# A change to a kernel

A Trainium2 kernel in raw Bass. Each change is traced through the code before it is run; then its result is given, and at the end why.

## The inputs

From the reference program:

~~~python
kernel_name = 'mk_hybrid_d1_jaxref_r8_99d317'
~~~

The reference program's inputs, by name, type and shape:

~~~text
L0_attn_a_x: float32 [16, 512, 128]
L0_attn_a_qkv_w: float32 [128, 384]
L0_attn_a_qkv_b: float32 [384]
L0_attn_a_out_w: float32 [128, 128]
L0_attn_a_out_b: float32 [128]
L0_attn_b_W_in: float32 [512, 128]
L0_attn_b_W_x: float32 [40, 256]
L0_attn_b_W_dt: float32 [256, 8]
L0_attn_b_b_dt: float32 [256]
L0_attn_b_A_log: float32 [256, 16]
L0_attn_b_W_bc: float32 [32, 256]
L0_attn_b_W_zy: float32 [256, 256]
L0_attn_b_W_mix: float32 [256, 256]
L0_attn_b_D: float32 [256]
L0_attn_b_ln_gamma: float32 [256]
L0_attn_b_ln_beta: float32 [256]
L0_attn_b_W_out: float32 [128, 256]
L0_ffn_router_w: float32 [8, 128]
L0_ffn_gate_w: float32 [8, 128, 256]
L0_ffn_gate_b: float32 [8, 256]
L0_ffn_up_w: float32 [8, 128, 256]
L0_ffn_up_b: float32 [8, 256]
L0_ffn_down_w: float32 [8, 256, 128]
L0_ffn_down_b: float32 [8, 128]
~~~

## The kernel

This version passes the check below. Parts that the changes do not touch are left out, as marked.

~~~python
from contextlib import ExitStack
import numpy as np
import concourse.bass as bass
from concourse import mybir
P = 128
F32 = mybir.dt.float32
U32 = mybir.dt.uint32
ALU = mybir.AluOpType
ACT = mybir.ActivationFunctionType
AX = mybir.AxisListType.X
B, T, DM = 16, 512, 128
TB = T // P
NH, HD = 16, 8
HG = 4
SCALE = HD ** -0.5
NE, DF = 8, 256
FB = DF // P
DI, NS, DR = 256, 16, 8
DB = DI // P
GC = 8
NG = DI // GC
NR = 32 // GC
ITERS, STEP, EPS = 8, 0.99, 1e-5
TH = T // 2
HB = TH // P
RING = (0, 1, 2, 4)
NHID, NPROD = 8, 8
LAG = 2
ORDER = [16 * h + NR * q + r for h in range(DB) for r in range(NR) for q in range(4)]
class Place:
    def __init__(self, seq, section, turn=0):
        self.seq, self.section, self.turn = seq, section, turn
class Signal:
    def __init__(self, sem, before, turn, behind, unit=1):
        self.sem, self.n, self.unit = sem, (before, turn, behind), unit
        self.seen = [0, 0, 0]
        self.total = before + ITERS * turn + behind
    def up(self, at):
        self.seen[at.section] += 1
        return self.unit
    def count(self, at, k):
        before, turn, _ = self.n
        skipped = (0, before, before + ITERS * turn)[at.section]
        value = at.seq * (self.total * self.unit) + (skipped + k) * self.unit
        return value + at.turn * (turn * self.unit) if at.section == 1 else value
    def last(self, at):
        return self.count(at, self.seen[at.section])
def hybrid_kernel(nc, t, out):
    with ExitStack() as ctx:
        sems = []
        def sb(name, shape, dt=F32):
            return ctx.enter_context(nc.sbuf_tensor(name, shape, dt))
        def signal(name, before=0, turn=0, behind=0, unit=1):
            s = Signal(ctx.enter_context(nc.semaphore(name)), before, turn, behind, unit)
            sems.append((name, s))
            return s
        ps = ctx.enter_context(nc.psum_tensor("ps", [P, 8, 512], F32))
        WEIGHTS = {
# ... lines 59 to 70 left out
        ident = w["ident"]
        eps = sb("eps", [P, 1])
        held = sb("held", [P, 32])
        gamma_s = sb("gamma_s", [P, DB])
        beta_s = sb("beta_s", [P, DB])
        decay = sb("decay", [P, NG])
        mix_y = sb("mix_y", [P, DB, DI])
        hend = sb("hend", [P, NG])
        mix_xd = sb("mix_xd", [P, DB, DI])
        mix_yd = sb("mix_yd", [P, DB, DI])
        x_in = sb("x_in", [P, TB, DM])
        x_res = sb("x_res", [P, TB, DM])
        x_out = sb("x_out", [P, TB, DM])
        xn = sb("xn", [P, TB, DM])
        xnT = sb("xnT", [P, T])
        stats = sb("stats", [P, TB, 6])
        meanvar = sb("meanvar", [P, TB, 2])
        std = sb("std", [P, TB])
        rstd = sb("rstd", [P, TB])
        nmr = sb("nmr", [P, TB])
# ... lines 91 to 93 left out
        def piece(n):
            at, used[0] = used[0], used[0] + n
            assert used[0] <= NG * T
            return region[:, at:at + n]
        work = sb("work", [P, (NHID + NPROD) * TH])
# ... lines 99 to 103 left out
        scr = third[:, 6144:10240]
        def ring(at, n):
            return work[:, at * T:(at + n) * T].rearrange("p (k t) -> p k t", t=T)
        kmask = piece(NH * T).rearrange("p (h t) -> p h t", h=NH)
# ... lines 108 to 114 left out
        QT = scr[:, 3584:4096]
        KT = work[:, 4 * T:5 * T]
# ... lines 117 to 122 left out
        rt = sb("rt", [P, 8, TB, NE])
        top = sb("top", [P, TB, 8])
        topi = sb("topi", [P, TB, 8], U32)
        topf = sb("topf", [P, TB, 8])
        rs = sb("rs", [P, 4, TB])
        cT = sb("cT", [NE, T])
        gs = ring(0, 2)
        hid = ring(2, 4).rearrange("p (e f) t -> p e f t", f=FB)
        acc = sb("acc", [P, TB, DM])
        xT = sb("xT", [P, DB, T])
        yT = sb("yT", [P, DB, T + 1])
        dtlow = sb("dtlow", [DR + 1, T])
        delta = sb("delta", [P, TB, DI])
        sp = [scr[:, 1024 * k:1024 * (k + 1)] for k in range(4)]
        bcs = sb("bcs", [P, HB, 2, NS])
        bcq = sb("bcq", [P, HB, 2, NS])
        b_norm = sb("b_norm", [P, HB, NS])
        c_norm = sb("c_norm", [P, HB, NS, GC])
# ... lines 141 to 152 left out
        loaded = ctx.enter_context(nc.semaphore("loaded"))
        prepared = ctx.enter_context(nc.semaphore("prepared"))
        prep_a = ctx.enter_context(nc.semaphore("prep_a"))
        prepared_v = ctx.enter_context(nc.semaphore("prepared_v"))
# ... lines 157 to 161 left out
        vchain = signal("vchain", 109, 16, 20)
        class Norm:
            def __init__(self, name, *n):
                self.var = signal(name + "_var", *n)
                self.std = signal(name + "_std", *n)
                self.xn = signal(name + "_xn", *n)
                self.turned = signal(name + "_turned", *n)
                self.xnT = signal(name + "_xnT", *n)
# ... lines 170 to 205 left out
        summed = signal("summed", NE, 0, NE)
        xT_done = signal("xT_done", 1)
        xT_copied = signal("xT_copied", 1)
        dt_done = signal("dt_done", 1)
        dt_copied = signal("dt_copied", 1)
        dl_done = signal("dl_done", 1)
        dl_copied = signal("dl_copied", 1)
        dl_neg = signal("dl_neg", 1)
        dl_exp = signal("dl_exp", 1)
        dl_w = signal("dl_w", 1)
        dl_ln = signal("dl_ln", 1)
        dl_ready = signal("dl_ready", 1)
        expanded = signal("expanded", 1)
# ... lines 219 to 252 left out
        bank = lambda n: ps[:, n, :]
        blocks = lambda n: ps[:, n, :].rearrange("p (b c) -> p b c", b=TB)
        wide = ps[:, 5:7, :].rearrange("p k c -> p (k c)").rearrange("p (b c) -> p b c", b=TB)
        du_groups = lambda tb: du[:, tb, :].rearrange("p (g c) -> p g c", c=GC)
        half5 = ps[:, 5, :].rearrange("p (b c) -> p b c", b=HB)
        half6 = ps[:, 6, :].rearrange("p (b c) -> p b c", b=HB)
# ... lines 259 to 261 left out
        def _(eng):
# ... lines 263 to 265 left out
            for name in WEIGHTS:
                eng.dma_start(w[name][:], t[name]).then_inc(loaded, 16)
            eng.dma_start(w_dt[0:DR, :], t["w_dt"]).then_inc(loaded, 16)
            eng.dma_start(w_dt[DR:DR + 1, :], t["b_dt"]).then_inc(loaded, 16)
            eng.dma_start(down_b[:], t["down_b"]).then_inc(stored.sem, 16)
            def load_experts():
                for dst, name in ((gate_w, "gate_w"), (up_w, "up_w"), (down_w, "down_w")):
                    eng.dma_start(dst, t[name]).then_inc(experts_loaded.sem, 16)
# ... lines 274 to 291 left out
        def _(eng):
            def turn_norm(at, n, dst):
                eng.wait_ge(n.xn.sem, n.xn.count(at, 1))
                for tb in range(TB):
                    mm = eng.transpose(dst[:, tb, :], xn[:, tb, :], ident[:])
                mm.then_inc(n.turned.sem, n.turned.up(at))
# ... lines 298 to 310 left out
                def score(u):
                    h, qb = divmod(u, TB)
                    if qb == 0:
                        eng.wait_ge(kmasked.sem, kmasked.count(at, h + 1))
                    if u == 0:
                        eng.wait_ge(qt_copied.sem, qt_copied.count(at, 1))
                    if u >= 3:
                        eng.wait_ge(exped.sem, exped.count(at, u - 2))
                    mm = eng.matmul(bank(u % 3), QT[:, qb * P:(qb + 1) * P], kmask[:, h, :],
                                    start=True, stop=True)
                    mm.then_inc(scored.sem, scored.up(at))
                def turn(u):
                    h, qb = divmod(u, TB)
                    eng.wait_ge(exped.sem, exped.count(at, u + 1))
                    if qb == 0 and h > 0:
                        eng.wait_ge(p_copied_v.sem, p_copied_v.count(at, h))
                        eng.wait_ge(p_copied_a.sem, p_copied_a.count(at, h))
                    for kb in range(TB):
                        mm = eng.transpose(ps[:, 3 + kb, qb * P:(qb + 1) * P],
                                           probs[:, u % 4, kb * P:(kb + 1) * P], ident[:])
                    if qb == TB - 1:
                        mm.then_inc(p_turned.sem, p_turned.up(at))
# ... lines 333 to 345 left out
                def turn_out(c):
                    eng.wait_ge(o_copied.sem, o_copied.count(at, c + 1))
                    for tb in range(TB):
                        mm = eng.transpose(blocks(7)[:, tb, :], oT[:, tb * P:(tb + 1) * P], ident[:])
                    mm.then_inc(o_turned.sem, o_turned.up(at))
# ... lines 351 to 377 left out
                def into(u):
                    e, f = divmod(u, FB)
                    if u >= 2:
                        eng.wait_ge(silued.sem, silued.count(at, u - 1))
                    mm = eng.matmul(bank(u % 2), gate_w[:, e, f * P:(f + 1) * P], xnT[:],
                                    start=True, stop=True)
                    mm.then_inc(gated.sem, gated.up(at))
                    if u >= 2:
                        eng.wait_ge(hidden.sem, hidden.count(at, u - 1))
                    mm = eng.matmul(bank(2 + u % 2), up_w[:, e, f * P:(f + 1) * P], xnT[:],
                                    start=True, stop=True)
                    mm.then_inc(upped.sem, upped.up(at))
                def down(e):
                    eng.wait_ge(hidden.sem, hidden.count(at, FB * (e + 1)))
                    if e >= 2:
                        eng.wait_ge(summed.sem, summed.count(at, e - 1))
                    for tb in range(TB):
                        for f in range(FB):
                            mm = eng.matmul(blocks(6 + e % 2)[:, tb, :],
                                            hid[:, e % 2, f, tb * P:(tb + 1) * P],
                                            down_w[:, e, f, :], start=(tb == 0 and f == 0),
                                            stop=(tb == TB - 1 and f == FB - 1))
                    mm.then_inc(downed.sem, downed.up(at))
# ... lines 401 to 418 left out
            def ssm_inputs(at):
# ... lines 420 to 429 left out
                mm.then_inc(dt_done.sem, dt_done.up(at))
                eng.wait_ge(dt_copied.sem, dt_copied.count(at, 1))
                for tb in range(TB):
                    mm = eng.matmul(wide[:, tb, :], dtlow[:, tb * P:(tb + 1) * P], w_dt[:],
                                    start=(tb % 2 == 0), stop=(tb % 2 == 1))
                mm.then_inc(dl_done.sem, dl_done.up(at))
                eng.wait_ge(dl_ready.sem, dl_ready.count(at, 1))
                eng.wait_ge(expanded.sem, expanded.count(at, 1))
                for g in range(NG):
                    if g >= 4:
                        eng.wait_ge(da_ready.sem, da_ready.count(at, g - 3))
                    for tb in range(TB):
                        mm = eng.transpose(blocks(RING[g % 4])[:, tb, :], group(tb // HB, tb % HB, g),
                                           ident[:])
                    mm.then_inc(dl_rep.sem, dl_rep.up(at))
            def group(hf, tb, g):
                return scan_in[:, hf, tb, g].rearrange("p n c -> p (n c)")
            def tokens(hf, tb, shift=1):
                at = (hf * HB + tb) * P + shift
                return slice(at, at + P)
            def front_x(at, hf, kf):
                for tb in range(HB):
                    for h in range(DB):
                        eng.matmul(ps[:, 7, tb * 32:(tb + 1) * 32], xT[:, h, tokens(hf, tb, 0)],
                                   w["w_x"][:, h, DR:DR + 2 * NS], start=(tb == 0 and h == 0),
                                   stop=False)
                for tb in range(HB):
                    for h in range(DB):
                        eng.matmul(half6[:, tb, :], xT[:, h, tokens(hf, tb, 0)], w["w_mix"][:, h, :],
                                   start=(tb == 0 and h == 0), stop=False)
            def front_y(at, hf, kf):
                eng.wait_ge(y_ready.sem, y_ready.count(at, kf + 1 if at.section else 1))
                for tb in range(HB):
                    for h in range(DB):
                        mm = eng.matmul(ps[:, 7, tb * 32:(tb + 1) * 32], yT[:, h, tokens(hf, tb, 0)],
                                        w["w_bc"][:, h, :], start=False,
                                        stop=(tb == HB - 1 and h == DB - 1))
                mm.then_inc(bc_done.sem, bc_done.up(at))
                for tb in range(HB):
                    for h in range(DB):
                        mm = eng.matmul(half6[:, tb, :], yT[:, h, tokens(hf, tb)], mix_y[:, h, :],
                                        start=False, stop=(tb == HB - 1 and h == DB - 1))
                mm.then_inc(u_done.sem, u_done.up(at))
            def front_c(at, hf, kf):
                eng.wait_ge(c_ready.sem, c_ready.count(at, kf + 1))
                for tb in range(HB):
                    mm = eng.transpose(ps[:, 7, TH + tb * P:TH + (tb + 1) * P],
                                       c_norm[:, tb].rearrange("p n c -> p (n c)"), ident[:])
                mm.then_inc(c_rep.sem, c_rep.up(at))
            def back_d(at, hf):
                for tb in range(HB):
                    for h in range(DB):
                        eng.matmul(half5[:, tb, :], xT[:, h, tokens(hf, tb, 0)], mix_xd[:, h, :],
                                   start=(tb == 0 and h == 0), stop=False)
                    for h in range(DB):
                        eng.matmul(half5[:, tb, :], yT[:, h, tokens(hf, tb)], mix_yd[:, h, :],
                                   start=False, stop=False)
            def back_z(at, hf, kb):
                eng.wait_ge(ysc_copied.sem, ysc_copied.count(at, kb + 1))
                for tb in range(HB):
                    for h in range(DB):
                        mm = eng.matmul(half5[:, tb, h * P:(h + 1) * P],
                                        yscT[:, h, tb * P:(tb + 1) * P], ident[:], start=False,
                                        stop=(tb == HB - 1 and h == DB - 1))
                mm.then_inc(z_done.sem, z_done.up(at))
            def back_v(at, hf, kb):
                eng.wait_ge(v_done.sem, v_done.count(at, kb + 1))
                for h in range(DB):
                    for tb in range(HB):
                        mm = eng.transpose(ps[:, 5, h * TH + tb * P:h * TH + (tb + 1) * P],
                                           vn[:, tb, h * P:(h + 1) * P], ident[:])
                mm.then_inc(vt_done.sem, vt_done.up(at))
            def sum_states(at, ks, k):
                eng.wait_ge(prod_done.sem, prod_done.count(at, NG // 2 * ks + 2 * k + 2))
                for s in range(4 * k, 4 * k + 4):
                    g = ORDER[s]
                    q, r, h = (g // NR) % 4, g % NR, g // 16
                    mm = eng.matmul(ps[32 * q:32 * q + 32, 3, h * TH:(h + 1) * TH],
                                    w["sel"][:, r, :], prod[:, s % NPROD, :],
                                    start=(r == 0), stop=(r == NR - 1))
                mm.then_inc(nsummed.sem, nsummed.up(at))
            def scan_unit(at, hf, ks, filled, kb, kf):
                other = 1 - hf
                follows = kb is not None
                for p in range(NG // 2):
# ... lines 515 to 525 left out
                    if follows and p < LAG:
                        sum_states(at, ks - 1, NG // 4 - LAG + p)
                    if p == 5 and follows:
                        eng.wait_ge(ysc_copied.sem, ysc_copied.count(at, ks + 1))
                    if p >= 5 and p % 2 == 1:
                        sum_states(at, ks, (p - 5) // 2)
                    if p == 2 and kf is not None:
                        front_x(at, other, kf)
                    if p == 3 and follows:
                        back_z(at, other, kb)
                    if p == 6 and follows:
                        back_v(at, other, kb)
                    if p == (8 if follows else 3) and kf is not None:
                        front_y(at, other, kf)
                    if p == (11 if follows else 6) and kf is not None:
                        front_c(at, other, kf)
                    if p == 14:
                        if kf is None:
                            eng.wait_ge(y_ready.sem, y_ready.count(at, 1))
                        back_d(at, hf)
                if kf is None:
                    for k in range(NG // 4 - LAG, NG // 4):
                        sum_states(at, ks, k)
            def ssm_output(at):
                eng.wait_ge(y_ready.sem, y_ready.count(at, 2))
                for e in range(DB):
                    eng.matmul(bank(e), w["w_in"][:, DI + e * P:DI + (e + 1) * P], xnT[:],
                               start=True, stop=False)
                    for h in range(DB):
                        mm = eng.matmul(bank(e), w["w_zy"][:, h, e * P:(e + 1) * P], yT[:, h, 0:T],
                                        start=False, stop=(h == DB - 1))
                mm.then_inc(z2_done.sem, z2_done.up(at))
                eng.wait_ge(gy_done.sem, gy_done.count(at, 1))
                for tb in range(TB):
                    for h in range(DB):
                        mm = eng.matmul(blocks(2)[:, tb, :], gy[:, h, tb * P:(tb + 1) * P],
                                        w["w_out"][:, h, :], start=(tb == 0 and h == 0),
                                        stop=(tb == TB - 1 and h == DB - 1))
                mm.then_inc(o2_done.sem, o2_done.up(at))
# ... lines 565 to 587 left out
        def _(eng):
            def root(at, n):
                eng.wait_ge(n.var.sem, n.var.count(at, 1))
                eng.activation(std[:], meanvar[:, :, 1], ACT.Sqrt, bias=eps[:]).then_inc(n.std.sem, n.std.up(at))
                eng.wait_ge(n.turned.sem, n.turned.count(at, 1))
                eng.activation(xnT[:], bank(4), ACT.Copy).then_inc(n.xnT.sem, n.xnT.up(at))
            def attention(at):
                root(at, n_att)
                eng.wait_ge(qk_turned.sem, qk_turned.count(at, 1))
                eng.activation(KT, bank(6), ACT.Copy).then_inc(kt_copied.sem, kt_copied.up(at))
                eng.activation(QT, bank(5), ACT.Copy).then_inc(qt_copied.sem, qt_copied.up(at))
                def exp(u):
                    eng.wait_ge(maxed.sem, maxed.count(at, u + 1))
                    if u >= 4 and u % TB == 0:
                        eng.wait_ge(p_turned.sem, p_turned.count(at, u // TB))
                    eng.activation(probs[:, u % 4, :], bank(u % 3), ACT.Exp,
                                                bias=nbias[:, u % 8:u % 8 + 1], scale=SCALE).then_inc(exped.sem, exped.up(at))
                def copy(h):
                    eng.wait_ge(p_turned.sem, p_turned.count(at, h + 1))
                    if h >= HG and h % HG == 0:
                        eng.wait_ge(pv_done.sem, pv_done.count(at, h // HG))
                    for kb in (2, 3):
                        ins = eng.activation(probsT[:, h % HG, kb, :], bank(3 + kb), ACT.Copy)
                    ins.then_inc(p_copied_a.sem, p_copied_a.up(at))
                def copy_out(c):
                    eng.wait_ge(pv_done.sem, pv_done.count(at, c + 1))
                    eng.activation(oT, bank(7), ACT.Copy).then_inc(o_copied.sem, o_copied.up(at))
                units = NH * TB
                for u in range(units + 8):
# ... lines 617 to 622 left out
                eng.wait_ge(a_turned.sem, a_turned.count(at, 1))
                eng.activation(attnT, bank(7), ACT.Copy).then_inc(a_copied.sem, a_copied.up(at))
            def mixture(at):
                root(at, n_moe)
                eng.wait_ge(r_shift.sem, r_shift.count(at, 1))
                eng.activation(rt[:, 1], rt[:, 0], ACT.Exp).then_inc(r_exp.sem, r_exp.up(at))
                def silu(u):
                    e, f = divmod(u, FB)
                    eng.wait_ge(gated.sem, gated.count(at, u + 1))
                    if u >= 2:
                        eng.wait_ge(hidden.sem, hidden.count(at, u - 1))
                    eng.activation(gs[:, u % 2, :], bank(u % 2), ACT.Silu,
                                                 bias=w["gate_b"][:, e, f:f + 1]).then_inc(silued.sem, silued.up(at))
                for u in range(4):
                    silu(u)
                eng.wait_ge(c_turned.sem, c_turned.count(at, 1))
                eng.activation(cT[:], ps[0:NE, 5, :], ACT.Copy).then_inc(comb_copied.sem, comb_copied.up(at))
                for u in range(4, NE * FB):
                    silu(u)
            def ssm_inputs(at):
                root(at, n_ssm)
                eng.wait_ge(xT_done.sem, xT_done.count(at, 1))
                eng.activation(
                    xT[:].rearrange("p h t -> p (h t)"),
                    ps[:, 5:7, :].rearrange("p h t -> p (h t)"), ACT.Copy).then_inc(xT_copied.sem, xT_copied.up(at))
                eng.wait_ge(dt_done.sem, dt_done.count(at, 1))
                eng.activation(dtlow[0:DR, :], ps[0:DR, 4, :], ACT.Copy).then_inc(dt_copied.sem, dt_copied.up(at))
                eng.wait_ge(dl_done.sem, dl_done.count(at, 1))
                eng.activation(
                    sp[0], ps[:, 5:7, :].rearrange("p h t -> p (h t)"), ACT.Copy).then_inc(dl_copied.sem, dl_copied.up(at))
                eng.wait_ge(dl_neg.sem, dl_neg.count(at, 1))
                eng.activation(sp[1], sp[1], ACT.Exp).then_inc(dl_exp.sem, dl_exp.up(at))
                eng.wait_ge(dl_w.sem, dl_w.count(at, 1))
                eng.activation(sp[3], sp[2], ACT.Ln).then_inc(dl_ln.sem, dl_ln.up(at))
                for g in range(NG):
                    eng.wait_ge(dl_rep.sem, dl_rep.count(at, g + 1))
                    eng.activation(da[:, g, :], bank(RING[g % 4]), ACT.Exp,
                                                   scale=decay[:, g:g + 1]).then_inc(da_ready.sem, da_ready.up(at))
            def front(at, hf, kf):
                eng.wait_ge(ss_done.sem, ss_done.count(at, kf + 1))
                eng.activation(nrm[:], ss[:], ACT.Sqrt).then_inc(nrm_done.sem, nrm_done.up(at))
                eng.wait_ge(c_rep.sem, c_rep.count(at, kf + 1))
                eng.activation(crep[:, hf, :], ps[:, 7, TH:T], ACT.Copy).then_inc(c_copied.sem, c_copied.up(at))
                eng.wait_ge(du_done.sem, du_done.count(at, kf + 1))
                eng.wait_ge(b_ready.sem, b_ready.count(at, kf + 1))
                for n in range(NS):
                    ins = eng.activation(scan_in[:, hf, 0, :, n, :], du_groups(0), ACT.Copy,
                                         scale=b_norm[:, 0, n:n + 1])
                ins.then_inc(filled_a.sem, filled_a.up(at))
            def back(at, hf, kb, last):
# ... lines 673 to 679 left out
                eng.activation(yscT[:].rearrange("p h t -> p (h t)"), bank(3),
                                                 ACT.Copy).then_inc(ysc_copied.sem, ysc_copied.up(at))
                eng.wait_ge(zvar.sem, zvar.count(at, kb + 1))
                eng.activation(std[:, 0:HB], meanvar[:, 0:HB, 1], ACT.Sqrt, bias=eps[:]).then_inc(zstd.sem, zstd.up(at))
# ... lines 684 to 694 left out
            def ssm_output(at):
                eng.wait_ge(z2_done.sem, z2_done.count(at, 1))
                eng.activation(gz.rearrange("p h t -> p (h t)"),
                                              ps[:, 0:2, :].rearrange("p h t -> p (h t)"), ACT.Silu).then_inc(z2_silu.sem, z2_silu.up(at))
            eng.wait_ge(loaded, 16 * n_loads)
            eng.activation(decay[:], w["a_log"][:], ACT.Exp).then_inc(prep_a, 1)
# ... lines 701 to 719 left out
        def _(eng):
            def hold(eng):
                holds.append(len(holds))
                eng.memset(held[:, holds[-1]:holds[-1] + 1], 0.0)
            holds = []
            def moments(at, src, done, nb=TB):
                for tb in range(nb):
                    ins = eng.bn_stats(stats[:, tb, :], src[:, tb, :])
                ins.then_inc(vchain.sem, vchain.up(at))
                eng.wait_ge(vchain.sem, vchain.last(at))
                hold(eng)
                for tb in range(nb):
                    ins = eng.bn_aggr(meanvar[:, tb, :], stats[:, tb, :])
                ins.then_inc(done.sem, done.up(at))
            def norm(at, n, src):
                moments(at, src, n.var)
                eng.wait_ge(n.std.sem, n.std.count(at, 1))
                eng.reciprocal(rstd[:], std[:]).then_inc(vchain.sem, vchain.up(at))
                eng.wait_ge(vchain.sem, vchain.last(at))
                for tb in range(TB):
                    ins = eng.tensor_scalar(xn[:, tb, :], src[:, tb, :], meanvar[:, tb, 0:1],
                                            rstd[:, tb:tb + 1], ALU.subtract, ALU.mult)
                ins.then_inc(n.xn.sem, n.xn.up(at))
# ... lines 743 to 776 left out
                def rowmax(u):
                    eng.wait_ge(scored.sem, scored.count(at, u + 1))
                    eng.tensor_reduce(smax[:, u % 8:u % 8 + 1], bank(u % 3), AX, ALU.max).then_inc(vchain.sem, vchain.up(at))
                    eng.wait_ge(vchain.sem, vchain.last(at))
                    eng.tensor_scalar(nbias[:, u % 8:u % 8 + 1], smax[:, u % 8:u % 8 + 1],
                                                   -SCALE, None, ALU.mult).then_inc(maxed.sem, maxed.up(at))
                def copy(h):
                    eng.wait_ge(p_turned.sem, p_turned.count(at, h + 1))
                    if h >= HG and h % HG == 0:
                        eng.wait_ge(pv_done.sem, pv_done.count(at, h // HG))
                    for kb in (0, 1):
                        ins = eng.tensor_copy(probsT[:, h % HG, kb, :], bank(3 + kb))
                    ins.then_inc(p_copied_v.sem, p_copied_v.up(at))
                def normalise(c):
                    eng.wait_ge(o_turned.sem, o_turned.count(at, c + 1))
                    o = blocks(7).rearrange("p b (j r) -> p b j r", r=32)
                    eng.reciprocal(rsum[:], o[:, :, :, HD]).then_inc(vchain.sem, vchain.up(at))
                    eng.wait_ge(vchain.sem, vchain.last(at))
                    dst = attn[:, :, c * HG * HD:(c + 1) * HG * HD].rearrange("p b (j r) -> p b j r", r=HD)
                    eng.tensor_tensor(
                        dst, o[:, :, :, 0:HD],
                        rsum[:].rearrange("p b (j o) -> p b j o", o=1).broadcast_to([P, TB, HG, HD]),
                        ALU.mult).then_inc(o_normed.sem, o_normed.up(at))
# ... lines 800 to 809 left out
            def mixture(at, dst, ready):
# ... lines 811 to 821 left out
                eng.wait_ge(vchain.sem, vchain.last(at))
                eng.tensor_tensor(rt[:, 2], rt[:, 1], per_token(rs[:, 2]), ALU.mult).then_inc(vchain.sem, vchain.up(at))
                eng.wait_ge(vchain.sem, vchain.last(at))
                hold(eng)
# ... lines 826 to 838 left out
                eng.tensor_tensor(
                    rt[:, 4], numbers, topf[:, :, 1:2].broadcast_to([P, TB, NE]), ALU.is_equal).then_inc(vchain.sem, vchain.up(at))
                eng.wait_ge(vchain.sem, vchain.last(at))
                eng.tensor_tensor(rt[:, 5], rt[:, 3], rt[:, 4], ALU.add).then_inc(vchain.sem, vchain.up(at))
                eng.wait_ge(vchain.sem, vchain.last(at))
                eng.tensor_tensor(rt[:, 6], rt[:, 5], rt[:, 2], ALU.mult).then_inc(vchain.sem, vchain.up(at))
                eng.wait_ge(vchain.sem, vchain.last(at))
                eng.tensor_reduce(rs[:, 3], rt[:, 6], AX, ALU.add).then_inc(vchain.sem, vchain.up(at))
                eng.wait_ge(vchain.sem, vchain.last(at))
                eng.tensor_scalar(rs[:, 1], rs[:, 3], 1e-9, None, ALU.add).then_inc(vchain.sem, vchain.up(at))
                eng.wait_ge(vchain.sem, vchain.last(at))
                eng.reciprocal(rs[:, 2], rs[:, 1]).then_inc(vchain.sem, vchain.up(at))
                eng.wait_ge(vchain.sem, vchain.last(at))
                eng.tensor_tensor(rt[:, 7], rt[:, 6], per_token(rs[:, 2]), ALU.mult).then_inc(r_comb.sem, r_comb.up(at))
                def hide(u):
                    e, f = divmod(u, FB)
                    eng.wait_ge(upped.sem, upped.count(at, u + 1))
                    eng.wait_ge(silued.sem, silued.count(at, u + 1))
                    if e >= 2 and f == 0:
                        eng.wait_ge(downed.sem, downed.count(at, e - 1))
                    eng.scalar_tensor_tensor(
                        out=hid[:, e % 2, f, :], in0=bank(2 + u % 2), scalar=w["up_b"][:, e, f:f + 1],
                        in1=gs[:, u % 2, :], op0=ALU.add, op1=ALU.mult).then_inc(hidden.sem, hidden.up(at))
                def add_expert(e):
                    eng.wait_ge(downed.sem, downed.count(at, e + 1))
                    to = dst if e == NE - 1 else acc
                    for tb in range(TB):
                        ins = eng.scalar_tensor_tensor(
                            out=to[:, tb, :], in0=blocks(6 + e % 2)[:, tb, :],
                            scalar=rt[:, 7, tb, e:e + 1], in1=acc[:, tb, :], op0=ALU.mult, op1=ALU.add)
                    ins.then_inc(summed.sem, summed.up(at))
                    if e == NE - 1:
                        return ins
                    eng.wait_ge(summed.sem, summed.count(at, e + 1))
                for u in range(4):
                    hide(u)
                eng.wait_ge(biased.sem, biased.count(at, 1))
                eng.tensor_tensor(acc[:], blocks(4), x_res[:], ALU.add).then_inc(vchain.sem, vchain.up(at))
                eng.wait_ge(vchain.sem, vchain.last(at))
                for e in range(NE):
                    if e == NE - 1 and ready is not None:
                        eng.wait_ge(stored.sem, stored.count(at, 1))
                    add_expert(e)
                    if e < NE - 2:
# ... lines 883 to 887 left out
            def ssm_inputs(at):
                norm(at, n_ssm, x_res)
                eng.wait_ge(dl_copied.sem, dl_copied.count(at, 1))
                eng.scalar_tensor_tensor(out=sp[1], in0=sp[0], scalar=-1.0, in1=sp[0],
                                                       op0=ALU.mult, op1=ALU.min).then_inc(dl_neg.sem, dl_neg.up(at))
                eng.wait_ge(dl_exp.sem, dl_exp.count(at, 1))
                eng.tensor_scalar(sp[2], sp[1], 1.0, None, ALU.add).then_inc(dl_w.sem, dl_w.up(at))
                eng.wait_ge(dl_w.sem, dl_w.count(at, 1))
                eng.scalar_tensor_tensor(out=sp[1], in0=sp[2], scalar=-1.0, in1=sp[1],
                                                          op0=ALU.add, op1=ALU.subtract).then_inc(vchain.sem, vchain.up(at))
                eng.wait_ge(vchain.sem, vchain.last(at))
                eng.wait_ge(dl_ln.sem, dl_ln.count(at, 1))
                eng.reciprocal(sp[2], sp[2]).then_inc(vchain.sem, vchain.up(at))
                eng.wait_ge(vchain.sem, vchain.last(at))
                eng.tensor_tensor(sp[1], sp[1], sp[2], ALU.mult).then_inc(vchain.sem, vchain.up(at))
                eng.wait_ge(vchain.sem, vchain.last(at))
                eng.tensor_tensor(sp[3], sp[3], sp[1], ALU.subtract).then_inc(vchain.sem, vchain.up(at))
                eng.wait_ge(vchain.sem, vchain.last(at))
                eng.scalar_tensor_tensor(
                    out=delta[:].rearrange("p b c -> p (b c)"), in0=sp[0], scalar=0.0, in1=sp[3],
                    op0=ALU.max, op1=ALU.add).then_inc(dl_ready.sem, dl_ready.up(at))
                eng.wait_ge(dl_ready.sem, dl_ready.count(at, 1))
                eng.memset(yT[:], 0.0).then_inc(y_ready.sem, y_ready.up(at))
                for tb in range(TB):
                    ins = eng.tensor_copy(
                        scan_in[:, tb // HB, tb % HB],
                        delta[:, tb, :].rearrange("p (g o c) -> p g o c", o=1, c=GC).broadcast_to([P, NG, NS, GC]))
                ins.then_inc(expanded.sem, expanded.up(at))
            def front_bc(at, hf, kf):
                eng.wait_ge(bc_done.sem, bc_done.count(at, kf + 1))
                eng.tensor_copy(bcs[:].rearrange("p b k n -> p (b k n)"),
                                                 ps[:, 7, 0:HB * 2 * NS]).then_inc(vchain.sem, vchain.up(at))
                eng.wait_ge(vchain.sem, vchain.last(at))
                eng.tensor_tensor(bcq[:], bcs[:], bcs[:], ALU.mult).then_inc(vchain.sem, vchain.up(at))
                eng.wait_ge(vchain.sem, vchain.last(at))
                eng.tensor_reduce(ss[:], bcq[:].rearrange("p b k n -> p (b k) n"),
                                                 AX, ALU.add).then_inc(ss_done.sem, ss_done.up(at))
            def front_norm(at, hf, kf):
                eng.wait_ge(nrm_done.sem, nrm_done.count(at, kf + 1))
                eng.tensor_scalar(rn[:], nrm[:], EPS, None, ALU.max).then_inc(vchain.sem, vchain.up(at))
                eng.wait_ge(vchain.sem, vchain.last(at))
                eng.reciprocal(rn[:], rn[:]).then_inc(vchain.sem, vchain.up(at))
                eng.wait_ge(vchain.sem, vchain.last(at))
                r = rn[:].rearrange("p (b k) -> p k b", k=2)
                eng.tensor_tensor(
                    c_norm[:], bcs[:, :, 1, :].rearrange("p b (n o) -> p b n o", o=1).broadcast_to([P, HB, NS, GC]),
                    r[:, 1].rearrange("p (b o q) -> p b o q", o=1, q=1).broadcast_to([P, HB, NS, GC]),
                    ALU.mult).then_inc(c_ready.sem, c_ready.up(at))
                eng.tensor_tensor(
                    b_norm[:], bcs[:, :, 0, :],
                    r[:, 0].rearrange("p (b o) -> p b o", o=1).broadcast_to([P, HB, NS]), ALU.mult).then_inc(b_ready.sem, b_ready.up(at))
            def front_du(at, hf, kf):
                eng.wait_ge(u_done.sem, u_done.count(at, kf + 1))
                eng.tensor_tensor(du[:], half6, delta[:, hf * HB:(hf + 1) * HB, :],
                                                 ALU.mult).then_inc(du_done.sem, du_done.up(at))
            def fill(at, hf, kf, ns):
                if ns[0] == 0:
                    eng.wait_ge(du_done.sem, du_done.count(at, kf + 1))
                    eng.wait_ge(b_ready.sem, b_ready.count(at, kf + 1))
                for n in ns:
                    ins = eng.tensor_scalar(scan_in[:, hf, 1, :, n, :], du_groups(1),
                                            b_norm[:, 1, n:n + 1], None, ALU.mult)
                if ns[-1] == NS - 1:
                    ins.then_inc(filled_v.sem, filled_v.up(at))
            def back_var(at, hf, kb):
                eng.wait_ge(z_done.sem, z_done.count(at, kb + 1))
                moments(at, half5, zvar, HB)
            def back_norm(at, hf, kb):
                eng.wait_ge(zstd.sem, zstd.count(at, kb + 1))
                eng.reciprocal(rstd[:, 0:HB], std[:, 0:HB]).then_inc(vchain.sem, vchain.up(at))
                eng.wait_ge(vchain.sem, vchain.last(at))
                eng.scalar_tensor_tensor(
                    out=nmr[:, 0:HB], in0=meanvar[:, 0:HB, 0], scalar=-1.0, in1=rstd[:, 0:HB],
                    op0=ALU.mult, op1=ALU.mult).then_inc(znmr.sem, znmr.up(at))
            def back_y(at, hf, kb):
                eng.wait_ge(vt_done.sem, vt_done.count(at, kb + 1))
                eng.wait_ge(ytmp_done.sem, ytmp_done.count(at, kb + 1))
                for h in range(DB):
                    ins = eng.scalar_tensor_tensor(
                        out=yT[:, h, hf * TH + 1:(hf + 1) * TH + 1], in0=ps[:, 5, h * TH:(h + 1) * TH],
                        scalar=gamma_s[:, h:h + 1], in1=ytmp[:, h, :], op0=ALU.mult, op1=ALU.add)
                ins.then_inc(y_ready.sem, y_ready.up(at))
            def scan_unit(at, hf, ks, kb, kf):
                other = 1 - hf
                follows = kb is not None
                for s in range(NG):
# ... lines 974 to 982 left out
                    if hf == 0 and s % NHID == NHID - 1:
                        eng.wait_ge(scanned.sem, scanned.count(at, NG * ks + s + 1))
                        eng.tensor_copy(hend[:, s - NHID + 1:s + 1], hst[:, :, TH - 1]
                                        ).then_inc(vchain.sem, vchain.up(at))
                        eng.wait_ge(vchain.sem, vchain.last(at))
                    if follows:
                        if s == 8:
                            back_var(at, other, kb)
                        if s == 11:
                            back_norm(at, other, kb)
                        if s == 14 and kf is not None:
                            back_y(at, other, kb)
                    if kf is not None:
                        if s == (18 if follows else 8):
                            front_bc(at, other, kf)
                        if s == (20 if follows else 11):
                            front_norm(at, other, kf)
                        if s == (23 if follows else 14):
                            front_du(at, other, kf)
                        if s >= 24:
                            fill(at, other, kf, (2 * s - 48, 2 * s - 47))
            def ssm_output(at):
                eng.wait_ge(z2_silu.sem, z2_silu.count(at, 1))
                eng.tensor_tensor(gy, gz, yT[:, :, 1:T + 1], ALU.mult).then_inc(gy_done.sem, gy_done.up(at))
                eng.wait_ge(o2_done.sem, o2_done.count(at, 1))
                eng.tensor_tensor(x_res[:], blocks(2), x_res[:], ALU.add).then_inc(x3_ready.sem, x3_ready.up(at))
                eng.wait_ge(x3_ready.sem, x3_ready.count(at, 1))
            eng.memset(eps[:], EPS)
# ... lines 1011 to 1016 left out
            ins = eng.tensor_scalar(mix_y[:], w["w_mix"][:], -1.0, None, ALU.mult)
            ins.then_inc(prepared_v, 1)
            eng.wait_ge(prepared_v, 1)
            for h in range(DB):
                ins = eng.tensor_tensor(mix_y[:, h, h * P:(h + 1) * P], mix_y[:, h, h * P:(h + 1) * P],
                                        ident[:], ALU.add)
            ins.then_inc(prepared_v, 1)
            eng.wait_ge(prepared_v, 2)
            for h in range(DB):
                eng.tensor_tensor(mix_xd[:, h, :], w["w_mix"][:, h, :], w["skip"][:], ALU.mult)
                ins = eng.tensor_tensor(mix_yd[:, h, :], mix_y[:, h, :], w["skip"][:], ALU.mult)
            ins.then_inc(prepared, 1)
            eng.wait_ge(prepared, 1)
            with eng.Fori(0, B) as b:
                at = Place(b, 0)
                attention(at)
# ... lines 1033 to 1053 left out
        def _(eng):
            def attention(at):
                eng.wait_ge(kt_copied.sem, kt_copied.count(at, 1))
                for h in range(NH):
                    eng.tensor_tensor(
                        kmask[:, h, :], KT, w["headmask"][:, h:h + 1].broadcast_to([P, T]), ALU.mult).then_inc(kmasked.sem, kmasked.up(at))
            def scan_unit(at, hf, ks, ready, carried):
                sums = NG // 4 * ks + (LAG if carried else 0)
                for p in range(NG // 2):
                    eng.wait_ge(scanned.sem, scanned.count(at, NG * ks + 2 * p + 2))
                    if p == 0:
                        eng.wait_ge(c_copied.sem, c_copied.count(at, ready))
                    if p % 2 == 0 and (p >= NPROD // 2 or carried):
                        eng.wait_ge(nsummed.sem, nsummed.count(at, sums + p // 2 - 1))
                    s = 2 * p % NHID
                    eng.tensor_tensor(
                        prod[:, s:s + 2, :], hst[:, s:s + 2, :],
                        crep[:, hf:hf + 1, :].broadcast_to([P, 2, TH]), ALU.mult).then_inc(prod_done.sem, prod_done.up(at))
            eng.wait_ge(loaded, 16 * n_loads)
            with eng.Fori(0, B) as b:
# ... lines 1074 to 1083 left out
def _rows(a):
    return np.ascontiguousarray(a.reshape(-1, P, a.shape[-1]).transpose(1, 0, 2))
def kernel(**inputs):
# ... lines 1087 to 1121 left out
    for name, v in arrays.items():
        v = np.ascontiguousarray(v)
        in_map["in_" + name] = v
        tensors[name] = nc.dram_tensor("in_" + name, v.shape, F32, kind="ExternalInput").ap()
    out = nc.dram_tensor("out", (B, T, DM), F32, kind="ExternalOutput").ap()
# ... lines 1127 to 1130 left out
~~~

## The check

Each version is built for the chip and then run in the instruction-level simulator with its race detector on. The run must end, and the outputs must be finite and agree with the reference within bounds. A version can fail by a data race, a semaphore race, a deadlock, NaN or inf, wrong values, a read of memory that it has not written, or a refusal by the build. The simulator fills memory that was never written with NaN and refuses most reads of bytes that still belong to an earlier tile.

## Change 1, to the kernel above

~~~diff
--- before.py
+++ after.py
@@ -25,6 +25,8 @@
 HB = TH // P
 RING = (0, 1, 2, 4)
 NHID, NPROD = 8, 8
+PE_X, PE_Z, PE_V, PE_Y, PE_C, PE_D = 3, 3, 7, 9, 11, 15
+DVE_VAR, DVE_NORM, DVE_Y, DVE_BC, DVE_BCN, DVE_DU, DVE_FILL = 7, 9, 12, 16, 18, 19, 22
 LAG = 2
 ORDER = [16 * h + NR * q + r for h in range(DB) for r in range(NR) for q in range(4)]
 class Place:
@@ -76,12 +78,10 @@
         decay = sb("decay", [P, NG])
         mix_y = sb("mix_y", [P, DB, DI])
         hend = sb("hend", [P, NG])
-        mix_xd = sb("mix_xd", [P, DB, DI])
         mix_yd = sb("mix_yd", [P, DB, DI])
         x_in = sb("x_in", [P, TB, DM])
         x_res = sb("x_res", [P, TB, DM])
         x_out = sb("x_out", [P, TB, DM])
-        xn = sb("xn", [P, TB, DM])
         xnT = sb("xnT", [P, T])
         stats = sb("stats", [P, TB, 6])
         meanvar = sb("meanvar", [P, TB, 2])
@@ -126,11 +126,15 @@
         topf = sb("topf", [P, TB, 8])
         rs = sb("rs", [P, 4, TB])
         cT = sb("cT", [NE, T])
+        xn = work[:, 7 * T:8 * T].rearrange("p (b c) -> p b c", b=TB)
         gs = ring(0, 2)
         hid = ring(2, 4).rearrange("p (e f) t -> p e f t", f=FB)
-        acc = sb("acc", [P, TB, DM])
-        xT = sb("xT", [P, DB, T])
+        acc = work[:, 6 * T:7 * T].rearrange("p (b c) -> p b c", b=TB)
+        xT = ring(0, DB)
         yT = sb("yT", [P, DB, T + 1])
+        x_mixed = sb("x_mixed", [P, TB, DI])
+        x_skip = sb("x_skip", [P, TB, DI])
+        x_bc = sb("x_bc", [P, TB, 2 * NS])
         dtlow = sb("dtlow", [DR + 1, T])
         delta = sb("delta", [P, TB, DI])
         sp = [scr[:, 1024 * k:1024 * (k + 1)] for k in range(4)]
@@ -209,6 +213,9 @@
         dt_done = signal("dt_done", 1)
         dt_copied = signal("dt_copied", 1)
         dl_done = signal("dl_done", 1)
+        xmix_done = signal("xmix_done", 1)
+        x_mixed_v = signal("x_mixed_v", 1)
+        x_mixed_a = signal("x_mixed_a", 1)
         dl_copied = signal("dl_copied", 1)
         dl_neg = signal("dl_neg", 1)
         dl_exp = signal("dl_exp", 1)
@@ -433,8 +440,22 @@
                     mm = eng.matmul(wide[:, tb, :], dtlow[:, tb * P:(tb + 1) * P], w_dt[:],
                                     start=(tb % 2 == 0), stop=(tb % 2 == 1))
                 mm.then_inc(dl_done.sem, dl_done.up(at))
+                for tb in range(TB):
+                    for h in range(DB):
+                        eng.matmul(ps[:, 7, tb * 32:(tb + 1) * 32], xT[:, h, tb * P:(tb + 1) * P],
+                                   w["w_x"][:, h, DR:DR + 2 * NS], start=(tb == 0 and h == 0),
+                                   stop=(tb == TB - 1 and h == DB - 1))
+                for tb in range(TB):
+                    for h in range(DB):
+                        mm = eng.matmul(ps[:, tb // HB, (tb % HB) * DI:(tb % HB + 1) * DI],
+                                        xT[:, h, tb * P:(tb + 1) * P], w["w_mix"][:, h, :],
+                                        start=(tb % HB == 0 and h == 0),
+                                        stop=(tb % HB == HB - 1 and h == DB - 1))
+                mm.then_inc(xmix_done.sem, xmix_done.up(at))
                 eng.wait_ge(dl_ready.sem, dl_ready.count(at, 1))
                 eng.wait_ge(expanded.sem, expanded.count(at, 1))
+                eng.wait_ge(x_mixed_v.sem, x_mixed_v.count(at, 1))
+                eng.wait_ge(x_mixed_a.sem, x_mixed_a.count(at, 1))
                 for g in range(NG):
                     if g >= 4:
                         eng.wait_ge(da_ready.sem, da_ready.count(at, g - 3))
@@ -449,14 +470,11 @@
                 return slice(at, at + P)
             def front_x(at, hf, kf):
                 for tb in range(HB):
-                    for h in range(DB):
-                        eng.matmul(ps[:, 7, tb * 32:(tb + 1) * 32], xT[:, h, tokens(hf, tb, 0)],
-                                   w["w_x"][:, h, DR:DR + 2 * NS], start=(tb == 0 and h == 0),
-                                   stop=False)
+                    eng.matmul(ps[:, 7, tb * 32:(tb + 1) * 32], ident[:], x_bc[:, hf * HB + tb, :],
+                               start=(tb == 0), stop=False)
                 for tb in range(HB):
-                    for h in range(DB):
-                        eng.matmul(half6[:, tb, :], xT[:, h, tokens(hf, tb, 0)], w["w_mix"][:, h, :],
-                                   start=(tb == 0 and h == 0), stop=False)
+                    eng.matmul(half6[:, tb, :], ident[:], x_mixed[:, hf * HB + tb, :],
+                               start=(tb == 0), stop=False)
             def front_y(at, hf, kf):
                 eng.wait_ge(y_ready.sem, y_ready.count(at, kf + 1 if at.section else 1))
                 for tb in range(HB):
@@ -478,9 +496,8 @@
                 mm.then_inc(c_rep.sem, c_rep.up(at))
             def back_d(at, hf):
                 for tb in range(HB):
-                    for h in range(DB):
-                        eng.matmul(half5[:, tb, :], xT[:, h, tokens(hf, tb, 0)], mix_xd[:, h, :],
-                                   start=(tb == 0 and h == 0), stop=False)
+                    eng.matmul(half5[:, tb, :], ident[:], x_skip[:, hf * HB + tb, :],
+                               start=(tb == 0), stop=False)
                     for h in range(DB):
                         eng.matmul(half5[:, tb, :], yT[:, h, tokens(hf, tb)], mix_yd[:, h, :],
                                    start=False, stop=False)
@@ -529,17 +546,17 @@
                         eng.wait_ge(ysc_copied.sem, ysc_copied.count(at, ks + 1))
                     if p >= 5 and p % 2 == 1:
                         sum_states(at, ks, (p - 5) // 2)
-                    if p == 2 and kf is not None:
+                    if p == PE_X and kf is not None:
                         front_x(at, other, kf)
-                    if p == 3 and follows:
+                    if p == PE_Z and follows:
                         back_z(at, other, kb)
-                    if p == 6 and follows:
+                    if p == PE_V and follows:
                         back_v(at, other, kb)
-                    if p == (8 if follows else 3) and kf is not None:
+                    if p == (PE_Y if follows else 3) and kf is not None:
                         front_y(at, other, kf)
-                    if p == (11 if follows else 6) and kf is not None:
+                    if p == (PE_C if follows else 6) and kf is not None:
                         front_c(at, other, kf)
-                    if p == 14:
+                    if p == PE_D:
                         if kf is None:
                             eng.wait_ge(y_ready.sem, y_ready.count(at, 1))
                         back_d(at, hf)
@@ -643,7 +660,7 @@
                 root(at, n_ssm)
                 eng.wait_ge(xT_done.sem, xT_done.count(at, 1))
                 eng.activation(
-                    xT[:].rearrange("p h t -> p (h t)"),
+                    xT.rearrange("p h t -> p (h t)"),
                     ps[:, 5:7, :].rearrange("p h t -> p (h t)"), ACT.Copy).then_inc(xT_copied.sem, xT_copied.up(at))
                 eng.wait_ge(dt_done.sem, dt_done.count(at, 1))
                 eng.activation(dtlow[0:DR, :], ps[0:DR, 4, :], ACT.Copy).then_inc(dt_copied.sem, dt_copied.up(at))
@@ -654,6 +671,11 @@
                 eng.activation(sp[1], sp[1], ACT.Exp).then_inc(dl_exp.sem, dl_exp.up(at))
                 eng.wait_ge(dl_w.sem, dl_w.count(at, 1))
                 eng.activation(sp[3], sp[2], ACT.Ln).then_inc(dl_ln.sem, dl_ln.up(at))
+                eng.wait_ge(xmix_done.sem, xmix_done.count(at, 1))
+                eng.activation(x_bc[:].rearrange("p b c -> p (b c)"), ps[:, 7, 0:P], ACT.Copy)
+                eng.activation(x_mixed[:].rearrange("p b c -> p (b c)"),
+                               ps[:, 0:2, :].rearrange("p k c -> p (k c)"), ACT.Copy
+                               ).then_inc(x_mixed_a.sem, x_mixed_a.up(at))
                 for g in range(NG):
                     eng.wait_ge(dl_rep.sem, dl_rep.count(at, g + 1))
                     eng.activation(da[:, g, :], bank(RING[g % 4]), ACT.Exp,
@@ -873,7 +895,7 @@
                 for u in range(4):
                     hide(u)
                 eng.wait_ge(biased.sem, biased.count(at, 1))
-                eng.tensor_tensor(acc[:], blocks(4), x_res[:], ALU.add).then_inc(vchain.sem, vchain.up(at))
+                eng.tensor_tensor(acc, blocks(4), x_res[:], ALU.add).then_inc(vchain.sem, vchain.up(at))
                 eng.wait_ge(vchain.sem, vchain.last(at))
                 for e in range(NE):
                     if e == NE - 1 and ready is not None:
@@ -908,6 +930,10 @@
                     op0=ALU.max, op1=ALU.add).then_inc(dl_ready.sem, dl_ready.up(at))
                 eng.wait_ge(dl_ready.sem, dl_ready.count(at, 1))
                 eng.memset(yT[:], 0.0).then_inc(y_ready.sem, y_ready.up(at))
+                eng.wait_ge(x_mixed_a.sem, x_mixed_a.count(at, 1))
+                eng.tensor_tensor(x_skip[:], x_mixed[:],
+                                  w["skip"][:].rearrange("p (o c) -> p o c", o=1).broadcast_to([P, TB, DI]),
+                                  ALU.mult).then_inc(x_mixed_v.sem, x_mixed_v.up(at))
                 for tb in range(TB):
                     ins = eng.tensor_copy(
                         scan_in[:, tb // HB, tb % HB],
@@ -986,21 +1012,22 @@
                                         ).then_inc(vchain.sem, vchain.up(at))
                         eng.wait_ge(vchain.sem, vchain.last(at))
                     if follows:
-                        if s == 8:
+                        if s == DVE_VAR:
                             back_var(at, other, kb)
-                        if s == 11:
+                        if s == DVE_NORM:
                             back_norm(at, other, kb)
-                        if s == 14 and kf is not None:
+                        if s == DVE_Y and kf is not None:
                             back_y(at, other, kb)
                     if kf is not None:
-                        if s == (18 if follows else 8):
+                        if s == (DVE_BC if follows else 8):
                             front_bc(at, other, kf)
-                        if s == (20 if follows else 11):
+                        if s == (DVE_BCN if follows else 11):
                             front_norm(at, other, kf)
-                        if s == (23 if follows else 14):
+                        if s == (DVE_DU if follows else 14):
                             front_du(at, other, kf)
-                        if s >= 24:
-                            fill(at, other, kf, (2 * s - 48, 2 * s - 47))
+                        n = 2 * (s - DVE_FILL)
+                        if 0 <= n < NS:
+                            fill(at, other, kf, (n, n + 1))
             def ssm_output(at):
                 eng.wait_ge(z2_silu.sem, z2_silu.count(at, 1))
                 eng.tensor_tensor(gy, gz, yT[:, :, 1:T + 1], ALU.mult).then_inc(gy_done.sem, gy_done.up(at))
@@ -1023,7 +1050,6 @@
             ins.then_inc(prepared_v, 1)
             eng.wait_ge(prepared_v, 2)
             for h in range(DB):
-                eng.tensor_tensor(mix_xd[:, h, :], w["w_mix"][:, h, :], w["skip"][:], ALU.mult)
                 ins = eng.tensor_tensor(mix_yd[:, h, :], mix_y[:, h, :], w["skip"][:], ALU.mult)
             ins.then_inc(prepared, 1)
             eng.wait_ge(prepared, 1)
~~~

### Trace

1. The hunks in order.
- Constants `PE_*`, `DVE_*`: new slots in the `scan_unit` loops.
- `mix_xd` and the tensor `xn` are removed.
- `xn`, `acc`, `xT` become views of `work`; new `x_mixed`, `x_skip` [P,4,256], `x_bc` [P,4,32].
- Signals `xmix_done`, `x_mixed_v`, `x_mixed_a`, one count each before the loop.
- PE `ssm_inputs`: matmuls into bank 7 and banks 0, 1; two waits before the `dl_rep` loop.
- `front_x`, `back_d`: identity matmuls from `x_bc`, `x_mixed`, `x_skip`.
- PE `scan_unit`: front_x 2→3, back_v 6→7, front_y 8→9, back_d 14→15.
- ACT: `xT.rearrange`; copies of banks 7 and 0:2.
- DVE: `acc` operand; `x_skip` product; slots moved; `mix_xd` line dropped.

2. Layout of `work`. It holds 16·256 = 4096 = 8·T columns. `gs` is 0T:2T, `hid` 2T:6T, `KT` 4T:5T, `acc` 6T:7T, `xn` 7T:8T, `xT` 0T:2T. `acc` and `xn` are in bounds and clear of `gs` and `hid`. Growth per partition: +4096+4096+512, −2048 (`mix_xd`) −2048 (`xn`) −2048 (`acc`) −4096 (`xT`) = −1536 bytes. The places of `hst`, `prod` and the attention views in `work` are left out.

3. Is `xn` overwritten while live? DVE `norm` writes it, PE `turn_norm` reads it after `n.xn`. In `mixture` the DVE writes to `hid` touch other columns. The scan, which probably uses all of `work`, starts after `dl_rep`, later on PE than `turn_norm`. The norm after the scan follows `ssm_output`, where DVE waits on `o2_done`, which comes after PE's last `sum_states` read of `prod`. The printed lines show no overlap.

4. Does the ACT write of `xT` collide with `gs`? The last reader of `gs` is DVE `hide`; DVE then runs `norm(at, n_ssm, x_res)`, PE waits `n.xn`, ACT waits `xT_done`. `add_expert(7)` waits `downed` count 8, and `down(7)` waits `hidden` count 16, so the reads of `gs` have completed. All readers of `xT` are now in PE `ssm_inputs`; the last carries `xmix_done`, ACT waits on it, and PE waits `x_mixed_a` before any `dl_rep` transpose. Scan writes to `work` come later through `da_ready`.

5. New matmuls, banks. Bank 7 columns 0:128 for tb 0..3, `start` only on the first; later column blocks find bits clear and overwrite, as the Trainium skill page "PSUM — Partial Sum Buffer" states. Banks 0 and 1: tb 0,1 go to bank 0 columns 0:256, 256:512; tb 2,3 to bank 1, with `start` at tb 0 and 2. Earlier readers: bank 7 by `add_expert(7)`, banks 0, 1 by `silu`; `summed`/`hidden` chains and the norm precede. `wide` is banks 5:7, i.e. 5 and 6, disjoint. ACT alone reads banks 7, 0, 1 after `xmix_done`. `RING` banks 0, 1 are rewritten after `eng.wait_ge(x_mixed_a.sem, ...)`. The `x_bc` copy has no increment of its own, but precedes the `x_mixed` copy in the ScalarE FIFO; the `x_mixed_a` increment covers it. The flat copy (k c) = (tb//2, tb%2, 256) equals (b c).

6. Deadlock in `ssm_inputs`? PE reaches `xmix_done` needing only `dt_copied`. ACT waits `dl_w`, then `xmix_done`. DVE waits `dl_ln`, then `x_mixed_a`, then raises `x_mixed_v` and `expanded`. No cycle. `x_skip` = (x·w_mix)·skip replaces x·(w_mix·skip); skip scales output columns, and `w["skip"][:]` was an operand against [P,256], so the rearrange fits. `tokens(hf, tb, 0)` is block `hf*HB+tb`, matching the new indices. Both DVE inputs start at partition 0. Removing `mix_xd` removes no wait.

7. Cross-engine order in a unit with `follows` and `kf`. PE step p feeds the DVE scan; the lines joining them are left out. The chain:
- `back_z` p=3 → `back_var` s=7; `back_norm` s=9 → ACT `vn` → `back_v` p=7 → `back_y` s=12 → `front_y` p=9 → `front_bc` s=16 → `front_norm` s=18 → `front_c` p=11; `front_du` s=19 needs `u_done` from p=9.
- DVE reaching s=7 needs PE at p=3, which covers steps 6, 7 if PE step p serves s=2p, 2p+1 before the extras. s=12 needs p=7: PE at p=7 needs `sum_states(1)`, `prod_done` 4, `scanned` 8, and `v_done` from s=9. Both are met before s=12 finishes. `scanned` is raised before the extras.
- s=16 needs p=9: `sum_states(2)` needs `prod_done` 6, `scanned` 12, and `y_ready` from s=12. Met. Pool p=4 waits `nsummed` sums+1, i.e. k=0 at PE p=5. Met.
- If `hst` slot reuse makes step s wait for prod of s−8: s=16 needs Pool p=4, done. p=11: `sum_states(3)` needs `scanned` 16, `c_ready` s=18. No cycle appears.

8. Bank 7 and 6 reuse. `front_x` at p=3 clears bank 7 and 6; earlier readers are `front_bc`, the `crep` copy and `front_du` of the previous unit; moving later only adds distance. In the unit without `follows`, `front_x` and `front_y` both sit at p=3, with `front_x` first in code. `front_c` writes bank 7 after `c_ready`, which follows `front_bc` through `vchain`, `ss_done`, `nrm_done`.

9. Bank 5. `back_d` at p=15 starts a group in bank 5 after `back_y` (s=12) read it. With `kf`, `front_y` waited `y_ready` at p=9; without, the wait at `PE_D` moves along with it. `back_z` of the next unit accumulates on it.

10. Does the earlier `fill` overwrite `scan_in[:, other]` early? n = 0 at s=22, n = 14 at s=29, `ns[-1]` = 15 raises `filled_v` once; s=30 gives 16, skipped. All 16 states are written. The other half was consumed in the previous unit. `du` and `b_norm` are written at s=19, 18, after the previous ACT `front` reads; `front_y` in this unit follows PE's use of the filled half. `vchain` counts are unchanged: no `vchain` increment is added.

11. `hend` copy at s=7, 15, 23 stands before the extras and is unaffected. `back_var` at s=7 writes `meanvar`, `back_norm` waits `zstd`; ACT order in `back` and `front` is consistent with step 7.

12. No fault follows from the printed lines. The riskiest new access is `xT` sharing `work` with `gs` and the scan buffers; second is the tightened schedule of step 7, resting partly on unseen lines. The forecast is a pass.

Verdict before the run: it passes the check (chance of passing: 72 in 100).

### Result

The version passed the check.

## Why change 1 passed

A near version failed with a data race:

~~~text
PsumBankConflict: PSUM bank conflict (core 0): DVE READ(ps) and the earlier Activation READ(ps) both use PSUM bank 0, partitions 0-31, and nothing orders them: the earlier instruction is Activation instruction #135 and engine DVE is only synchronized with Activation instructions through #133.
Prior Instruction I-2978 : ACT Activation out=[dt.float32@x_mixed_set:[[1024, 128], [1, 1024]]] in=[dt.float32@ps_set:[[4096, 128], [1, 1024]], 0, 1, 0] func=ActivationFunctionType.Copy  update:S[x_mixed_a]++1
[cut]
~~~

From that version to this one (the hunks that bear on the fault; 3 others are left out):

~~~diff
--- before.py
+++ after.py
@@ -929,6 +931,6 @@
                 eng.wait_ge(dl_ready.sem, dl_ready.count(at, 1))
                 eng.memset(yT[:], 0.0).then_inc(y_ready.sem, y_ready.up(at))
-                eng.wait_ge(xmix_done.sem, xmix_done.count(at, 1))
-                eng.tensor_tensor(x_skip[:], ps[:, 0:2, :].rearrange("p k (b c) -> p (k b) c", b=HB),
+                eng.wait_ge(x_mixed_a.sem, x_mixed_a.count(at, 1))
+                eng.tensor_tensor(x_skip[:], x_mixed[:],
                                   w["skip"][:].rearrange("p (o c) -> p o c", o=1).broadcast_to([P, TB, DI]),
                                   ALU.mult).then_inc(x_mixed_v.sem, x_mixed_v.up(at))
~~~

The exposed place is the emptying of PSUM banks 0 and 1 after `xmix_done`, since both `x_mixed` and `x_skip` come from that product. In this version only ScalarE reads `ps[:, 0:2, :]`. VectorE waits with `eng.wait_ge(x_mixed_a.sem, x_mixed_a.count(at, 1))` and reads the SBUF copy `x_mixed[:]`. TensorE also waits on `x_mixed_a` before the `RING` transposes rewrite those banks.

In the near version VectorE waited only on `xmix_done` and read `ps[:, 0:2, :]` itself. ScalarE's copy is released by the same count, so nothing ordered the two reads. The message names I-2978, the Copy into `x_mixed` that raises `x_mixed_a`, against a DVE read of bank 0, likely the `x_skip` product. DVE was synchronised through Activation #133, likely the `Ln` that raises `dl_ln`, and the copy is #135.

The rule is that two engines must not access one bank and 32-partition quadrant unordered, even when both only read. It comes from the message and from the Trainium skill page "PSUM — Partial Sum Buffer", which reports a `PSUM_COLLISION` error and wrong read data on trn2. Neither version was run on a chip.

The trace in hindsight. Step 5 decided it with "ACT alone reads banks 7, 0, 1 after `xmix_done`"; step 6 recorded the DVE wait on `x_mixed_a`. Step 12 ranked the `xT` view and the schedule highest and left out this bank read, where the near version broke.

Step 11 is false in "`hend` copy at s=7, 15, 23": `s % NHID == NHID - 1` over 32 steps also holds at s=31.

Steps 3, 4, 7, 8 and 10 rested partly on left-out lines or a guess: the places of `hst` and `prod` in `work`, other readers of `xT`, and the waits joining PE and DVE scan steps. The pass settles these doubts for the simulator's check only.

To carry over. When one matmul result in PSUM feeds both ScalarE and VectorE, check that only one engine reads a given bank and 32-partition quadrant, or that the second read is ordered after the first, for example by a wait on the first reader's increment. A shared wait on the matmul's semaphore does not order the two reads.
